# A change to a kernel

A Trainium2 kernel in Tile for eight cores. Each change is traced through the code before it is run; then its result is given, and at the end why.

## The inputs

From the reference program:

~~~python
kernel_name = 'mk_macaron_d1_jaxref_r8_1c05da'
_drawn_inputs = setup_float32
def setup_float32(seed: int=0):
    np.random.seed(seed)
    _w = jnp.asarray
    def _L0_attn_setup():
        import jax, jax.numpy as jnp
        import numpy as np
        LR = 0.001
        def _mlp(params, h):
            W1, b1, W2, b2 = params
            return jax.nn.silu(h @ W1 + b1) @ W2 + b2
        key = jax.random.key(0)
        ks = jax.random.split(key, 6)
        B, S, D = (8, 256, 128)
        sc = 1.0 / np.sqrt(D)
        x = jax.random.normal(ks[0], (B, S, D), dtype=jnp.float32)
        W_Q = jax.random.normal(ks[1], (D, D), dtype=jnp.float32) * sc
        W_KV = jax.random.normal(ks[2], (D, 2 * D), dtype=jnp.float32) * sc
        W1 = jax.random.normal(ks[3], (D, D), dtype=jnp.float32) * sc
        b1 = jnp.zeros((D,), dtype=jnp.float32)
        W2 = jax.random.normal(ks[4], (D, D), dtype=jnp.float32) * sc
        b2 = jnp.zeros((D,), dtype=jnp.float32)
        return {'x': x, 'W_Q': W_Q, 'W_KV': W_KV, 'W1': W1, 'b1': b1, 'W2': W2, 'b2': b2}
    _L0_attn_in = _L0_attn_setup()
    def _L0_ffn_setup():
        import jax, jax.numpy as jnp
        import numpy as np
        TOP_K = 2
        def _mlp(x, w_fc, w_proj):
            return jnp.square(jax.nn.relu(x @ w_fc.T)) @ w_proj.T
        key = jax.random.key(0)
        ks = jax.random.split(key, 6)
        B, S, D, E = (4, 256, 128, 8)
        d_ff = 4 * D
        x = jax.random.normal(ks[0], (B, S, D), dtype=jnp.float32)
        router_w = jax.random.normal(ks[1], (E, D), dtype=jnp.float32) * 0.02
        w_fc = jax.random.normal(ks[2], (E, d_ff, D), dtype=jnp.float32) * 0.02
        w_proj = jax.random.normal(ks[3], (E, D, d_ff), dtype=jnp.float32) * 0.02
        shared_fc = jax.random.normal(ks[4], (d_ff, D), dtype=jnp.float32) * 0.02
        shared_proj = jax.random.normal(ks[5], (D, d_ff), dtype=jnp.float32) * 0.02
        return {'x': x, 'router_w': router_w, 'w_fc': w_fc, 'w_proj': w_proj, 'shared_fc': shared_fc, 'shared_proj': shared_proj}
    _L0_ffn_in = _L0_ffn_setup()
    _d = {'L0_attn_x': _L0_attn_in['x'], 'L0_attn_W_Q': _L0_attn_in['W_Q'], 'L0_attn_W_KV': _L0_attn_in['W_KV'], 'L0_attn_W1': _L0_attn_in['W1'], 'L0_attn_b1': _L0_attn_in['b1'], 'L0_attn_W2': _L0_attn_in['W2'], 'L0_attn_b2': _L0_attn_in['b2'], 'L0_ffn_router_w': _L0_ffn_in['router_w'], 'L0_ffn_w_fc': _L0_ffn_in['w_fc'], 'L0_ffn_w_proj': _L0_ffn_in['w_proj'], 'L0_ffn_shared_fc': _L0_ffn_in['shared_fc'], 'L0_ffn_shared_proj': _L0_ffn_in['shared_proj']}
    _x0 = _d['L0_attn_x']
    _d['L0_attn_x'] = jax.random.normal(jax.random.fold_in(jax.random.key(0), 1), (2, 1024, 128), dtype=_x0.dtype)
    del _x0
    return _d
def setup_float32(seed=0):
    import zlib
    import numpy as np
    out = dict(_drawn_inputs(seed))
    spreads = {'L0_attn_b1': (0.0, 0.1), 'L0_attn_b2': (0.0, 0.1)}
    factors = {'L0_attn_W_KV': 4.576,
     'L0_ffn_router_w': 3.979,
     'L0_ffn_w_fc': 3.785,
     'L0_ffn_w_proj': 3.454}
    for name, (base, spread) in spreads.items():
        noise = np.random.default_rng([zlib.crc32(name.encode()), seed]).standard_normal(out[name].shape)
        drawn = base * np.exp(spread * noise) if base else spread * noise
        out[name] = jnp.asarray(drawn.astype(out[name].dtype))
    for name, factor in factors.items():
        out[name] = (out[name] * factor).astype(out[name].dtype)
    return out
def setup_inputs():
    return {k: jnp.asarray(v).astype(jnp.bfloat16) for k, v in setup_float32(0).items()}
~~~

## The kernel

This version passes the check below. Lines that stand in the diff are not repeated here, as marked.

~~~python
import concourse.bass as bass
import concourse.tile as tile
from concourse import mybir
F32 = mybir.dt.float32
BF = mybir.dt.bfloat16
H16 = mybir.dt.float16
ALU = mybir.AluOpType
ACT = mybir.ActivationFunctionType
AX = mybir.AxisListType
GROUP = [list(range(8))]
G = 0.001 * 2.0 / 256.0
NCH = 16
def input_shard_spec():
    return {"L0_attn_x": (None, ("core_a", "core_b", "hbm"), None)}
def kernel(tc: tile.TileContext, ins: dict, outs: list) -> None:
    nc = tc.nc
    x = ins["L0_attn_x"]
    out = outs[0]
    V, S, P, T = nc.vector, nc.scalar, nc.gpsimd, nc.tensor
    with tc.sbuf_pool(name="const", bufs=1) as cp:
        x_in = cp.tile([128, 2, 128], BF, name="x_in")
        for b in range(2):
            (nc.sync if b == 0 else nc.scalar).dma_start(
                out=x_in[b * 64 : (b + 1) * 64, :, :],
                in_=x[b, :, :].rearrange("(p i) d -> p i d", i=2),
            )
        fcn = cp.tile([128, 9, 4, 128], BF, name="fcn")
        wpn = cp.tile([128, 9, 512], BF, name="wpn")
        nc.sync.dma_start(out=fcn[:, 8], in_=ins["L0_ffn_shared_fc"][:, :].rearrange("(p k) d -> p k d", k=4))
        nc.scalar.dma_start(out=wpn[:, 8], in_=ins["L0_ffn_shared_proj"][:, :])
        rw = cp.tile([8, 128], BF, name="rw")
        nc.scalar.dma_start(out=rw[:], in_=ins["L0_ffn_router_w"][:, :])
        for e in range(0, 8, 2):
            nc.sync.dma_start(
                out=fcn[:, e : e + 2],
                in_=ins["L0_ffn_w_fc"][e : e + 2, :, :].rearrange("e (p k) d -> p e k d", k=4),
            )
            nc.sync.dma_start(
                out=wpn[:, e : e + 2],
                in_=ins["L0_ffn_w_proj"][e : e + 2, :, :].rearrange("e d f -> d e f"),
            )
        wq = cp.tile([128, 128], BF, name="wq")
        wkv = cp.tile([128, 256], BF, name="wkv")
        w1n = cp.tile([128, 128], BF, name="w1n")
        w2n = cp.tile([128, 128], BF, name="w2n")
        brow = cp.tile([1, 2, 128], BF, name="brow")
        nc.sync.dma_start(out=wkv[:], in_=ins["L0_attn_W_KV"][:, :])
        nc.sync.dma_start(out=wq[:], in_=ins["L0_attn_W_Q"][:, :])
        nc.sync.dma_start(out=w1n[:], in_=ins["L0_attn_W1"][:, :])
# ... lines 50 to 82 stand in the diff
            V.tensor_copy(iw[i][:, 0:128], idh[:])
        wt = cp.tile([128, 9, 8, 128], BF, name="wt")
        rwt = cp.tile([128, 8], F32, name="rwt")
        x32 = cp.tile([128, 2, 128], F32, name="x32")
        x1 = cp.tile([128, 2, 128], F32, name="x1")
# ... lines 88 to 98 stand in the diff
            st = sp.tile([128, 2, 6], F32, name=f"st{tagp}")
            mv = sp.tile([128, 2, 2], F32, name=f"mv{tagp}")
            rs = sp.tile([128, 2, 1], F32, name=f"rs{tagp}")
            for i in range(2):
                V.bn_stats(st[:, i, :], src[:, i, :])
            for i in range(2):
                V.bn_aggr(mv[:, i, :], st[:, i, :])
            V.tensor_scalar(rs[:], mv[:, :, 1:2], 1e-5, None, op0=ALU.add)
            P.tensor_tensor(rs[:], rs[:], mhalf[:], op=ALU.pow)
            for i in range(2):
                V.tensor_scalar(dst[:, i, :], src[:, i, :], mv[:, i, 0:1], rs[:, i, :],
                                op0=ALU.subtract, op1=ALU.mult)
        def ffn(src, dst, tagp, load_weights):
            with tc.sbuf_pool(name=f"ffn{tagp}", bufs=1) as sp, tc.sbuf_pool(name=f"ffw{tagp}", bufs=4) as wp, \
                 tc.psum_pool(name=f"ffp{tagp}", bufs=1) as pp:
                order = [8] + list(range(8))
                def prep_w(n):
                    e = order[n]
                    tp = pp.tile([128, 8, 128], BF, tag="tp", bufs=2, name="tp")
                    for k in range(4):
                        T.transpose(tp[:, k, :], fcn[:, e, k, :], idb[:])
                    for k in range(4):
                        T.transpose(tp[:, 4 + k, :], wpn[:, e, k:512:4], idb[:])
                    if n in (3, 6):
                        S.copy(wt[:, e], tp[:])
                    else:
                        V.tensor_copy(wt[:, e], tp[:])
                xes = {}
                h2s = {}
                def pair(m):
                    cb = pp.tile([128, 2, 256], F32, tag="sm", bufs=2, name="cb")
                    for j in range(2):
                        T.matmul(cb[:, j, :], sel[:, 2 * m + j, :], sct[:], start=(j == 0), stop=True,
                                 skip_group_check=True)
                    xe = wp.tile([128, 2, 256], H16, tag="xe", bufs=4, name="xe")
                    V.tensor_tensor(xe[:], cb[:], xt16[:].unsqueeze(1).broadcast_to([128, 2, 256]), op=ALU.mult)
                    xes[2 * m] = xe[:, 0, :]
                    xes[2 * m + 1] = xe[:, 1, :]
                def fc(n):
                    e = order[n]
                    xe = xs16[:] if e == 8 else xes[e]
                    h2 = wp.tile([128, 4, 256], H16, tag="h2", bufs=4, name="h2")
                    h2s[n] = h2
                    for kk in range(2):
                        nb = 2 * n + kk
                        hp = pp.tile([128, 2, 256], F32, tag="hp", bufs=3, name="hp")
                        for k in range(2):
                            T.matmul(hp[:, k, :], wt[:, e, 2 * kk + k, :], xe, start=(k == 0), stop=True,
                                     skip_group_check=True)
                        r = wp.tile([128, 2, 256], H16, tag="r", bufs=4, name="r")
                        if not load_weights and nb in (5, 11):
                            V.tensor_scalar(r[:], hp[:], 0.0, None, op0=ALU.max)
                        else:
                            S.activation(r[:], hp[:], ACT.Relu)
                        eng = P if nb in (2, 4, 7, 9, 12, 14) else V
                        eng.tensor_tensor(h2[:, 2 * kk : 2 * kk + 2, :], r[:], r[:], op=ALU.mult)
                def proj(n):
                    e = order[n]
                    for k in range(4):
                        for i in range(2):
                            T.matmul(yp[:, i, :], h2s[n][:, k, i * 128 : (i + 1) * 128], wt[:, e, 4 + k, :],
                                     start=(n == 0 and k == 0 and i == 0), stop=(n == 8 and k == 3),
                                     skip_group_check=True)
                xn = sp.tile([128, 2, 128], F32, name=f"xn{tagp}")
                layernorm(sp, src, xn, tagp)
                xtp = pp.tile([128, 2, 128], F32, tag="sm", bufs=2, name=f"xtp{tagp}")
                for i in range(2):
                    T.transpose(xtp[:, i, :], xn[:, i, :], id32[:])
                xt32 = sp.tile([128, 256], F32, name=f"xt32{tagp}")
                xt16 = sp.tile([128, 256], H16, name=f"xt16{tagp}")
                xs16 = sp.tile([128, 256], H16, name=f"xs16{tagp}")
                V.tensor_copy(xt32[:], xtp[:].rearrange("p a b -> p (a b)"))
                S.activation(xs16[:], xtp[:].rearrange("p a b -> p (a b)"), ACT.Copy, scale=0.125)
                P.tensor_copy(xt16[:], xt32[:])
                if load_weights:
                    rwp = pp.tile([128, 8], BF, tag="sm", bufs=2, name="rwp")
                    T.transpose(rwp[:], rw[:], idb[:8, :8])
                    V.tensor_copy(rwt[:], rwp[:])
                lgp = pp.tile([128, 2, 8], F32, tag="sm", bufs=2, name=f"lgp{tagp}")
                for i in range(2):
                    T.matmul(lgp[:, i, :], xt32[:, i * 128 : (i + 1) * 128], rwt[:], start=(i == 0), stop=True,
                             skip_group_check=True)
                yp = pp.tile([128, 2, 128], F32, name=f"yp{tagp}")
                lm = sp.tile([128, 2, 16], F32, name=f"lm{tagp}")
                ex = sp.tile([128, 2, 16], F32, name=f"ex{tagp}")
                sq = sp.tile([128, 2, 16], F32, name=f"sq{tagp}")
                mk = sp.tile([128, 2, 8], F32, name=f"mk{tagp}")
                zz = sp.tile([128, 2, 1], F32, name=f"zz{tagp}")
                dn = sp.tile([128, 2, 1], F32, name=f"dn{tagp}")
                sc = sp.tile([128, 2, 8], F32, name=f"sc{tagp}")
                if load_weights:
                    prep_w(0)
                V.tensor_copy(lm[:, :, 0:8], lgp[:])
                for i in range(2):
                    V.max(lm[:, i, 8:16], lm[:, i, 0:8])
                V.tensor_tensor(mk[:], lm[:, :, 0:8], lm[:, :, 9:10].broadcast_to([128, 2, 8]), op=ALU.is_ge)
                V.tensor_tensor(ex[:], lm[:], lm[:, :, 8:9].broadcast_to([128, 2, 16]), op=ALU.subtract)
                S.activation(ex[:], ex[:], ACT.Exp, scale=0.5)
                fc(0)
                V.tensor_tensor(sq[:], ex[:], ex[:], op=ALU.mult)
                V.tensor_reduce(zz[:], sq[:, :, 0:8], axis=AX.X, op=ALU.add)
                V.tensor_tensor(dn[:], sq[:, :, 8:9], sq[:, :, 9:10], op=ALU.add)
                V.scalar_tensor_tensor(dn[:], zz[:], 1e-9, dn[:], op0=ALU.mult, op1=ALU.max)
                V.tensor_scalar(dn[:], dn[:], 64.0, None, op0=ALU.mult)
                P.tensor_tensor(dn[:], dn[:], mhalf[:], op=ALU.pow)
                V.tensor_tensor(mk[:], mk[:], ex[:, :, 0:8], op=ALU.mult)
                if load_weights:
                    prep_w(1)
                    prep_w(2)
                V.tensor_tensor(sc[:], mk[:], dn[:].broadcast_to([128, 2, 8]), op=ALU.mult)
                sctp = pp.tile([8, 2, 128], F32, tag="sm", bufs=2, name=f"sctp{tagp}")
                for i in range(2):
                    T.transpose(sctp[:, i, :], sc[:, i, :], id32[:])
                sct = sp.tile([8, 256], H16, name=f"sct{tagp}")
                V.tensor_copy(sct[:], sctp[:].rearrange("p a b -> p (a b)"))
                pair(0)
                fc(1)
                proj(0)
                for n in range(2, 9):
                    if n % 2 == 0 and n < 8:
                        pair(n // 2)
                    if load_weights and n + 1 < 9:
                        prep_w(n + 1)
                    fc(n)
                    proj(n - 1)
                proj(8)
                V.scalar_tensor_tensor(dst[:], yp[:], 32.0, src[:], op0=ALU.mult, op1=ALU.add)
        V.tensor_copy(x32[:], x_in[:])
        ffn(x32, x1, "a", True)
        with tc.sbuf_pool(name="zs", bufs=1) as sp, tc.psum_pool(name="zp", bufs=1) as pp:
            z16 = sp.tile([128, 2, 128], H16, name="z16")
            layernorm(sp, x1, z16, "z")
            ztp = pp.tile([128, 2, 128], H16, name="ztp")
            for i in range(2):
                T.transpose(ztp[:, i, :], z16[:, i, :], idh[:])
            V.tensor_copy(zt[:].rearrange("d (j i b p) -> d i b j p", j=2, i=2, b=2),
                          ztp[:].rearrange("d i (b j p) -> d i b j p", b=2, j=2))
            S.copy(zq[:], ztp[:].rearrange("p a b -> p (a b)"))
            with tc.collective(replica_groups=GROUP, shared_outs=[zall[:]], sems=1) as cc:
                cc.remote_dma_broadcast_einops(zall[:], zt[:], remote_sem=cc.sems[0], repeat="R p f -> S p R f")
                cc.wait_inc(cc.sems[0], 16, acquire=[zall[:]])
# ... lines 240 to 434 stand in the diff
                         skip_group_check=True)
            V.tensor_tensor(x2[:], xp[:], x1[:], op=ALU.add)
        y = cp.tile([128, 2, 128], BF, name="y")
        ffn(x2, y, "b", False)
        with tc.collective(replica_groups=GROUP, shared_outs=[ygat[:]], sems=1) as cc:
            cc.remote_dma_broadcast_einops(ygat[:], y[:].rearrange("p a b -> p (a b)"), remote_sem=cc.sems[0],
                                           repeat="R p f -> S p R f")
            cc.wait_inc(cc.sems[0], 16, acquire=[ygat[:]])
        for b in range(2):
            (nc.sync if b == 0 else nc.scalar).dma_start(
                out=out[b, :, :].rearrange("(r p i) d -> p r (i d)", i=2, p=64),
                in_=ygat[b * 64 : (b + 1) * 64, :, :],
            )
~~~

## The check

Each version is built for the chip and then run in the instruction-level simulator with its race detector on. The run must end, and the outputs must be finite and agree with the reference within bounds. A version can fail by a data race, a semaphore race, a deadlock, NaN or inf, wrong values, a read of memory that it has not written, or a refusal by the build. The simulator fills memory that was never written with NaN and refuses most reads of bytes that still belong to an earlier tile. Tile gives a tile its slot at its first write; tiles of one tag take their slots in the order in which the code first writes them, while other ready work may be reordered; a deadlock over slots is found when the kernel is built.

## Change 1, to the kernel above

~~~diff
--- before.py
+++ after.py
@@ -50,33 +50,41 @@
         nc.sync.dma_start(out=w2n[:], in_=ins["L0_attn_W2"][:, :])
         nc.sync.dma_start(out=brow[:, 0, :], in_=ins["L0_attn_b1"][:].rearrange("(o d) -> o d", o=1))
         nc.sync.dma_start(out=brow[:, 1, :], in_=ins["L0_attn_b2"][:].rearrange("(o d) -> o d", o=1))
-        maskg = cp.tile([128, 128], F32, name="maskg")
+        maskgx = cp.tile([128, 256], F32, name="maskgx")
         maskh = cp.tile([128, 128], F32, name="maskh")
+        maskq = cp.tile([128, 128], F32, name="maskq")
+        idneg = cp.tile([128, 128], BF, name="idneg")
+        idneg2 = cp.tile([128, 128], BF, name="idneg2")
+        onesneg = cp.tile([1, 128], BF, name="onesneg")
+        onesneg2 = cp.tile([1, 128], BF, name="onesneg2")
         ones16 = cp.tile([128, 128], H16, name="ones16")
         inv128 = cp.tile([128, 128], H16, name="inv128")
         id32 = cp.tile([128, 128], F32, name="id32")
         idb = cp.tile([128, 128], BF, name="idb")
         idh = cp.tile([128, 128], H16, name="idh")
         sel = cp.tile([8, 8, 128], H16, name="sel")
-        onesr = cp.tile([1, 128], BF, name="onesr")
         iw = [cp.tile([128, 256], H16, name=f"iw{i}") for i in range(2)]
         P.memset(id32[:], 1.0)
         P.affine_select(out=id32[:], in_=id32[:], compare_op=ALU.is_equal, fill=0.0, base=0,
                         pattern=[[1, 128]], channel_multiplier=-1)
         V.tensor_copy(idb[:], id32[:])
         V.tensor_copy(idh[:], id32[:])
-        P.memset(maskg[:], -G)
+        P.memset(maskgx[:], -G)
         for g4 in range(4):
-            P.affine_select(out=maskg[g4 * 32 : (g4 + 1) * 32, :], in_=maskg[g4 * 32 : (g4 + 1) * 32, :],
+            P.affine_select(out=maskgx[g4 * 32 : (g4 + 1) * 32, 0:128], in_=maskgx[g4 * 32 : (g4 + 1) * 32, 0:128],
                             compare_op=ALU.is_gt, fill=0.0, base=-(g4 // 2),
                             pattern=[[1, 2], [0, 2], [2, 32]], channel_multiplier=-2)
         P.memset(sel[:], 1.0)
         P.affine_select(out=sel[:], in_=sel[:], compare_op=ALU.is_equal, fill=0.0, base=0,
                         pattern=[[1, 8], [0, 128]], channel_multiplier=-1)
-        V.tensor_scalar(maskh[:], maskg[:], 0.5, None, op0=ALU.mult)
+        V.tensor_scalar(maskh[:], maskgx[:, 0:128], 0.5, None, op0=ALU.mult)
+        V.tensor_scalar(maskq[:], maskgx[:, 0:128], 0.25, None, op0=ALU.mult)
+        V.tensor_scalar(idneg[:], id32[:], -1.0 / G, None, op0=ALU.mult)
+        V.tensor_scalar(idneg2[:], id32[:], -2.0 / G, None, op0=ALU.mult)
+        V.memset(onesneg[:], -1.0 / G)
+        V.memset(onesneg2[:], -2.0 / G)
         V.memset(ones16[:], 1.0)
         V.memset(inv128[:], 1.0 / 128.0)
-        V.memset(onesr[:], 1.0)
         mhalf = cp.tile([128, 2, 1], F32, name="mhalf")
         V.memset(mhalf[:], -0.5)
         for i in range(2):
@@ -88,11 +96,7 @@
         x2 = cp.tile([128, 2, 128], F32, name="x2")
         zt = cp.tile([128, 256], H16, name="zt")
         zq = cp.tile([128, 256], H16, name="zq")
-        b20 = cp.tile([128, 1], F32, name="b20")
         zall = cp.tile([128, 8, 256], H16, name="zall")
-        w1b0 = cp.tile([128, 256], F32, name="w1b0")
-        w2f = cp.tile([128, 128], F32, name="w2f")
-        w2t0 = cp.tile([128, 128], F32, name="w2t0")
         qt = cp.tile([128, 256], H16, name="qt")
         ygat = cp.tile([128, 8, 256], BF, name="ygat")
         def layernorm(sp, src, dst, tagp):
@@ -240,195 +244,336 @@
             qp = pp.tile([128, 256], F32, name="qp")
             T.matmul(qp[:], wq[:], zq[:], start=True, stop=True)
             S.copy(qt[:], qp[:])
-            V.tensor_copy(w1b0[:, 0:128], w1n[:])
-            bp = pp.tile([128, 132], F32, name="bp")
-            T.matmul(bp[:, 0:128], onesr[:], brow[:, 0, :], start=True, stop=True, skip_group_check=True)
-            T.matmul(bp[:, 128:129], brow[:, 1, :], onesr[:, 0:1], start=False, stop=True, skip_group_check=True)
-            V.tensor_copy(w1b0[:, 128:256], bp[:, 0:128])
-            V.tensor_copy(b20[:], bp[:, 128:129])
-            w2tp = pp.tile([128, 128], BF, name="w2tp")
-            T.transpose(w2tp[:], w2n[:], idb[:])
-            V.tensor_copy(w2t0[:, 0:128], w2tp[:])
-            V.tensor_copy(w2f[:], w2n[:])
         with tc.sbuf_pool(name="ss", bufs=2) as sp, tc.psum_pool(name="sps", bufs=1) as pp:
-            w1c = [cp.tile([128, 256], H16, name=f"w1c{i}") for i in range(2)]
-            wcat = [cp.tile([128, 256], H16, name=f"wcat{i}") for i in range(2)]
-            aext = [cp.tile([128, 129], H16, name=f"aext{i}") for i in range(4)]
-            for i in range(4):
-                V.memset(aext[i][:, 128:129], 1.0)
-            u1 = pp.tile([128, 256], F32, name="u1")
-            u2 = pp.tile([128, 264], F32, name="u2")
-            def prework_k(c):
+            aext = [cp.tile([128, 129], H16, name=f"aext{i}") for i in range(2)]
+            for i in range(2):
+                V.memset(aext[i][:, 128:129], 2.0)
+            u = pp.tile([128, 400], F32, name="u")
+            T.matmul(u[:, 0:128], idneg[:], w1n[:], start=True, stop=False, skip_group_check=True)
+            T.matmul(u[:, 128:256], onesneg[:], brow[:, 0, :], start=False, stop=False, skip_group_check=True)
+            T.matmul(u[:, 256:384], w2n[:], idneg2[:], start=False, stop=False, skip_group_check=True)
+            T.matmul(u[:, 384:385], brow[:, 1, :], onesneg2[:, 0:1], start=False, stop=False, skip_group_check=True)
+            ops = []
+            last = {}
+            class Op:
+                __slots__ = ("eng", "dur", "deps", "fn", "prio", "end", "succ", "nd", "seq")
+            def add(eng, dur, fn, reads=(), writes=(), allocs=()):
+                o = Op()
+                o.eng, o.dur, o.fn, o.seq = eng, dur, fn, len(ops)
+                deps = set()
+                for n in reads:
+                    w, r, _ = last[n]
+                    deps.update(w)
+                for n in allocs:
+                    w, r, _ = last.get(n, ([], [], None))
+                    deps.update(w)
+                    deps.update(r)
+                    last[n] = ([o], [], o)
+                for n in writes:
+                    if n not in last:
+                        last[n] = ([], [], None)
+                    w, r, first = last[n]
+                    if first is not None:
+                        deps.add(first)
+                    deps.update(r)
+                    w.append(o)
+                for n in reads:
+                    last[n][1].append(o)
+                deps.discard(o)
+                o.deps = deps
+                ops.append(o)
+            LAT = {"PE": 0.21, "ACT": 0.17, "DVE": 0.14, "POOL": 0.2}
+            MM = 0.06
+            t_ = {}
+            def mm(out, lhsT, rhs, start=False):
+                T.matmul(out, lhsT, rhs, start=start, stop=False, skip_group_check=True)
+            def tl(key, shape, dt, tag, bufs=2):
+                t_[key] = sp.tile(shape, dt, tag=tag, bufs=bufs, name=tag)
+                return t_[key]
+            def pt(key, shape, tag):
+                t_[key] = pp.tile(shape, F32, tag=tag, bufs=1, name=tag)
+                return t_[key]
+            def w1_update(c):
+                def f():
+                    w = tl(("w1", c), [128, 256], H16, "w1")
+                    V.tensor_scalar(w[:], u[:, 0:256], -G, None, op0=ALU.mult)
+                add("DVE", 0.335, f, reads=["u1"], allocs=[f"w1{c % 2}"])
+            def w2_update(c):
+                ix = iw[c % 2]
+                def f():
+                    V.tensor_scalar(ix[:, 128:256], u[:, 256:384], -0.5 * G, None, op0=ALU.mult)
+                add("DVE", 0.2, f, reads=["u2"], allocs=[f"iw{c % 2}"])
+                def f():
+                    b = tl(("b2", c), [128, 1], F32, "b2")
+                    V.tensor_scalar(b[:], u[:, 384:385], -0.5 * G, None, op0=ALU.mult)
+                add("DVE", 0.07, f, reads=["u2"], allocs=[f"b2{c % 2}"])
+                def f():
+                    w = pt(("wx", c), [128, 256], "sb")
+                    mm(w[:], ix[:, 128:256], ix[:], True)
+                add("PE", 2 * MM, f, reads=[f"iw{c % 2}"], allocs=["sb"])
+                def f():
+                    w = tl(("wc", c), [128, 256], H16, "wc")
+                    S.activation(w[:], t_["wx", c][:], ACT.Copy, scale=0.5)
+                add("ACT", 0.264, f, reads=["sb"], allocs=[f"wc{c % 2}"])
+            def pre_k(c):
                 zc = zall[:, c // 2, (c % 2) * 128 : (c % 2) * 128 + 128]
-                kp = pp.tile([128, 256], F32, tag="pre", bufs=1, name="kp")
-                T.matmul(kp[:, 0:128], wkv[:, 0:128], zc, start=True, stop=True, skip_group_check=True)
-                T.matmul(kp[:, 128:256], zc, wkv[:, 0:128], start=False, stop=True, skip_group_check=True)
-                kk = sp.tile([128, 256], H16, tag="kk", bufs=3, name="kk")
-                S.copy(kk[:], kp[:])
-                return dict(kk=kk, zc=zc)
-            def prework_g(pre, prev):
-                kk = pre["kk"]
-                gp = pp.tile([128, 256], F32, tag="pre", bufs=1, name="gp")
-                T.matmul(gp[:, 0:128], kk[:, 0:128], kk[:, 0:128], start=True, stop=True, skip_group_check=True)
-                if prev is not None:
-                    T.matmul(gp[:, 128:256], prev["kk"][:, 0:128], kk[:, 0:128], start=False, stop=True,
-                             skip_group_check=True)
-                gg = sp.tile([128, 128], H16, tag="gg", name="gg")
-                V.scalar_tensor_tensor(gg[:], gp[:, 0:128], 1.0, maskh[:], op0=ALU.add, op1=ALU.mult)
-                pre["gg"] = gg
-                if prev is not None:
-                    gx = sp.tile([128, 128], H16, tag="gx", name="gx")
-                    S.activation(gx[:], gp[:, 128:256], ACT.Copy, scale=-0.5 * G, bias=-0.5 * G)
-                    pre["gx"] = gx
-            def prework_v(pre):
-                vp = pp.tile([128, 128], F32, tag="pre", bufs=1, name="vp")
-                T.matmul(vp[:], wkv[:, 128:256], pre["zc"], start=True, stop=True)
-                pre["vp"] = vp
-            def make_vpt(pre, b2c):
-                vpt = sp.tile([128, 128], H16, tag="vpt", name="vpt")
-                V.tensor_scalar(vpt[:], pre["vp"][:], -1.0, b2c[:], op0=ALU.mult, op1=ALU.add)
-                pre["vpt"] = vpt
-            def h_base(pre, w1, last):
-                kk = pre["kk"]
-                hp = pp.tile([128, 256], F32, tag="hp", bufs=2, name="hp")
-                T.matmul(hp[:, 128:256], kk[:, 0:128], w1[:, 0:128], start=True, stop=False, skip_group_check=True)
-                T.matmul(hp[:, 128:256], inv128[:], w1[:, 128:256], start=False, stop=False, skip_group_check=True)
-                T.matmul(hp[:, 0:128], w1[:, 0:128], kk[:, 0:128], start=False, stop=False, skip_group_check=True)
-                T.matmul(hp[:, 0:128], w1[:, 128:256], inv128[:], start=False, stop=False, skip_group_check=True)
-                pre["hp"] = hp
-            def h_step(hp, g, d):
-                T.matmul(hp[:, 128:256], g[:], d[:], start=False, stop=False, skip_group_check=True)
-                T.matmul(hp[:, 0:128], d[:], g[:], start=False, stop=False, skip_group_check=True)
-            def act_ta(hp, a):
-                tt = sp.tile([128, 128], H16, tag="tt", name="tt")
-                S.activation(tt[:], hp[:, 128:256], ACT.Tanh, scale=0.5)
-                S.activation(a[:, 0:128], hp[:, 128:256], ACT.Silu)
-                t1 = sp.tile([128, 128], H16, tag="t1", name="t1")
-                t2 = sp.tile([128, 128], H16, tag="t2", name="t2")
-                P.tensor_scalar(t1[:], tt[:], 1.0, None, op0=ALU.add)
-                V.tensor_scalar(t2[:], tt[:], -1.0, 1.0, op0=ALU.mult, op1=ALU.add)
-                return t1, t2
-            def act_at(hp):
-                at = sp.tile([128, 128], H16, tag="at", name="at")
-                S.activation(at[:], hp[:, 0:128], ACT.Silu)
-                return at
-            def slope(a, t1, t2):
-                qq = sp.tile([128, 128], H16, tag="qq", name="qq")
-                s2 = sp.tile([128, 128], H16, tag="s2", name="s2")
-                V.tensor_tensor(qq[:], a[:, 0:128], t2[:], op=ALU.mult)
-                V.tensor_tensor(s2[:], qq[:], t1[:], op=ALU.add)
-                return s2
-            for i in range(2):
-                V.tensor_copy(w1c[i][:], w1b0[:])
-            V.tensor_copy(iw[0][:, 128:256], w2t0[:])
-            V.tensor_copy(wcat[0][:, 0:128], w2f[:])
-            w22 = pp.tile([128, 128], F32, tag="pq", bufs=1, name="w22")
-            T.matmul(w22[:], iw[0][:, 128:256], iw[0][:, 128:256], start=True, stop=True)
-            V.tensor_copy(wcat[0][:, 128:256], w22[:])
-            pre = prework_k(0)
-            prework_g(pre, None)
-            prework_v(pre)
-            make_vpt(pre, b20)
-            h_base(pre, w1c[0], False)
-            prev = None
-            dprev = None
+                def f():
+                    kp = pt(("kp", c), [128, 256], "sa")
+                    mm(kp[:, 0:128], wkv[:, 0:128], zc, True)
+                    mm(kp[:, 128:256], zc, wkv[:, 0:128])
+                add("PE", 2 * MM, f, allocs=["sa"])
+                def f():
+                    kk = tl(("kk", c), [128, 256], H16, "kk", 3)
+                    KCOPY(kk[:], t_["kp", c][:])
+                add(*KENG, f, reads=["sa"], allocs=[f"kk{c % 3}"])
+            def pre_g(c):
+                def f():
+                    gp = pt(("gp", c), [128, 256], "sa")
+                    kk = t_["kk", c]
+                    mm(gp[:, 0:128], kk[:, 0:128], kk[:, 0:128], True)
+                    if c:
+                        mm(gp[:, 128:256], t_["kk", c - 1][:, 0:128], kk[:, 0:128])
+                add("PE", 2 * MM, f, reads=[f"kk{c % 3}"] + ([f"kk{(c - 1) % 3}"] if c else []), allocs=["sa"])
+                n = 256 if c else 128
+                def f():
+                    g = tl(("gg", c), [128, 256], H16, "gg")
+                    V.scalar_tensor_tensor(g[:, 0:n], t_["gp", c][:, 0:n], 1.0, maskgx[:, 0:n], op0=ALU.add, op1=ALU.mult)
+                add("DVE", 0.335, f, reads=["sa"], allocs=[f"gg{c % 2}"])
+            def pre_v(c):
+                zc = zall[:, c // 2, (c % 2) * 128 : (c % 2) * 128 + 128]
+                def f():
+                    vp = pt(("vp", c), [128, 128], "sa")
+                    mm(vp[:], wkv[:, 128:256], zc, True)
+                add("PE", MM, f, allocs=["sa"])
+                def f():
+                    v = tl(("v", c), [128, 128], H16, "v")
+                    S.activation(v[:], t_["vp", c][:], ACT.Identity, scale=-1.0, bias=t_["b2", c][:])
+                add("ACT", 0.158, f, reads=["sa", f"b2{c % 2}"], allocs=[f"v{c % 2}"])
+            def h_base(c):
+                def f():
+                    ht = pt(("ht", c), [128, 128], "ht")
+                    kk, w1 = t_["kk", c], t_["w1", c]
+                    mm(ht[:], w1[:, 0:128], kk[:, 0:128], True)
+                    mm(ht[:], w1[:, 128:256], inv128[:])
+                add("PE", 2 * MM, f, reads=[f"kk{c % 3}", f"w1{c % 2}"], allocs=["ht"])
+                def f():
+                    h = pt(("h", c), [128, 128], "h")
+                    kk, w1 = t_["kk", c], t_["w1", c]
+                    mm(h[:], kk[:, 0:128], w1[:, 0:128], True)
+                    mm(h[:], inv128[:], w1[:, 128:256])
+                add("PE", 2 * MM, f, reads=[f"kk{c % 3}", f"w1{c % 2}"], allocs=["h"])
+            def h_step(c, g0, dkey, dname):
+                def f():
+                    mm(t_["ht", c][:], t_[dkey][:], t_["gg", c][:, g0 : g0 + 128])
+                add("PE", MM, f, reads=[dname, f"gg{c % 2}"], writes=["ht"])
+                def f():
+                    mm(t_["h", c][:], t_["gg", c][:, g0 : g0 + 128], t_[dkey][:])
+                add("PE", MM, f, reads=[dname, f"gg{c % 2}"], writes=["h"])
+            def acts(c, n):
+                def f():
+                    t = tl(("tt", c, n), [128, 128], F32, "tt")
+                    S.activation(t[:], t_["ht", c][:], ACT.Tanh, scale=0.5)
+                add("ACT", 0.158, f, reads=["ht"], allocs=[f"tt{n}"])
+                def f():
+                    s = tl(("s", c, n), [128, 128], H16, "s")
+                    S.activation(s[:], t_["h", c][:], ACT.Derivative_silu)
+                add("ACT", 0.158, f, reads=["h"], allocs=[f"s{n}"])
+                def f():
+                    a = tl(("at", c, n), [128, 128], H16, "at")
+                    V.scalar_tensor_tensor(a[:], t_["tt", c, n][:], 1.0, t_["ht", c][:], op0=ALU.add, op1=ALU.mult)
+                add("DVE", 0.2, f, reads=["ht", f"tt{n}"], allocs=[f"at{n}"])
+            def a_token(c, n):
+                def f():
+                    a = pt(("ap", c, n), [128, 128], "sb")
+                    mm(a[:], t_["at", c, n][:], idh[:], True)
+                add("PE", MM, f, reads=[f"at{n}"], allocs=["sb"])
+                def f():
+                    ACOPY(aext[n][:, 0:128], t_["ap", c, n][:])
+                add(*AENG, f, reads=["sb"], allocs=[f"a{n}"])
+            def u1_add(c, dkey, dname):
+                def f():
+                    mm(u[:, 0:128], t_["kk", c][:, 128:256], t_[dkey][:])
+                    mm(u[:, 128:256], ones16[:], t_[dkey][:])
+                add("PE", 2 * MM, f, reads=[f"kk{c % 3}", dname], writes=["u1"])
+            def kcopy_pool(o, i):
+                P.tensor_copy(o, i)
+            KCOPY, KENG = kcopy_pool, ("POOL", 0.35)
+            ACOPY, AENG = kcopy_pool, ("POOL", 0.25)
+            add("PE", 0.0, lambda: None, allocs=["u1", "u2"])
+            w1_update(0)
+            w1_update(1)
+            w2_update(0)
+            pre_k(0)
+            pre_g(0)
+            pre_v(0)
+            h_base(0)
+            for c in range(NCH):
+                i, j = c % 2, (c + 1) % 2
+                ixn, wcn, vn = f"iw{i}", f"wc{i}", f"v{i}"
+                ix = iw[i]
+                acts(c, 0)
+                def f(c=c, ix=ix):
+                    fb = pt(("fb", c, 0), [128, 128], "fb")
+                    mm(fb[:], t_["v", c][:], ix[:, 128:256], True)
+                add("PE", MM, f, reads=[vn, ixn], allocs=["fb"])
+                def f(c=c):
+                    mm(t_["fb", c, 0][:], t_["at", c, 0][:], t_["wc", c][:, 128:256])
+                add("PE", MM, f, reads=["at0", wcn], writes=["fb"])
+                def f(c=c):
+                    pq = pt(("pq", c), [128, 256], "pq")
+                    mm(pq[:, 0:128], t_["at", c, 0][:], t_["at", c, 0][:], True)
+                add("PE", MM, f, reads=["at0"], allocs=["pq"])
+                def f(c=c, ix=ix):
+                    ea = pt(("ea", c, 0), [128, 256], "ea")
+                    mm(ea[:], t_["v", c][:], ix[:], True)
+                add("PE", 2 * MM, f, reads=[vn, ixn], allocs=["ea"])
+                def f(c=c):
+                    mm(t_["ea", c, 0][:], t_["at", c, 0][:], t_["wc", c][:])
+                add("PE", 2 * MM, f, reads=["at0", wcn], writes=["ea"])
+                def f(c=c, ix=ix):
+                    pq = t_["pq", c]
+                    mm(pq[:, 128:256], ix[:, 0:128], t_["v", c][:])
+                    mm(pq[:, 128:256], t_["wc", c][:, 0:128], t_["at", c, 0][:])
+                add("PE", 2 * MM, f, reads=["at0", wcn, vn], writes=["pq"])
+                def f(c=c):
+                    d = tl(("d", c, 0), [128, 128], H16, "d")
+                    V.tensor_tensor(d[:], t_["fb", c, 0][:], t_["s", c, 0][:], op=ALU.mult)
+                add("DVE", 0.2, f, reads=["fb", "s0"], allocs=["d0"])
+                h_step(c, 0, ("d", c, 0), "d0")
+                def f(c=c):
+                    l = tl(("l", c), [128, 128], H16, "l")
+                    V.scalar_tensor_tensor(l[:], t_["pq", c][:, 0:128], 4.0, maskq[:], op0=ALU.add, op1=ALU.mult)
+                add("DVE", 0.2, f, reads=["pq"], allocs=["l"])
+                def f(c=c):
+                    e = tl(("et", c), [128, 128], H16, "et")
+                    V.tensor_copy(e[:], t_["pq", c][:, 128:256])
+                add("DVE", 0.2, f, reads=["pq"], allocs=["et"])
+                def f(c=c):
+                    e = tl(("ef0", c), [128, 256], H16, "ef0")
+                    S.copy(e[:], t_["ea", c, 0][:])
+                add("ACT", 0.264, f, reads=["ea"], allocs=["ef0"])
+                def f(c=c):
+                    q = pt(("eq", c), [128, 128], "pq")
+                    mm(q[:], t_["et", c][:], t_["et", c][:], True)
+                add("PE", MM, f, reads=["et"], allocs=["pq"])
+                def f(c=c):
+                    m = tl(("m", c), [128, 128], H16, "m")
+                    V.tensor_tensor(m[:], t_["eq", c][:], maskh[:], op=ALU.mult)
+                add("DVE", 0.2, f, reads=["pq"], allocs=["m"])
+                def f(c=c):
+                    mm(t_["ea", c, 0][:], t_["l", c][:], t_["ef0", c][:])
+                add("PE", 2 * MM, f, reads=["l", "ef0"], writes=["ea"])
+                def f(c=c):
+                    e = tl(("ef1", c), [128, 256], H16, "ef1")
+                    S.copy(e[:], t_["ea", c, 0][:])
+                add("ACT", 0.264, f, reads=["ea"], allocs=["ef1"])
+                a_token(c, 0)
+                if c and c < NCH - 1:
+                    u1_add(c - 1, ("d", c - 1, 1), f"d1{j}")
+                    w1_update(c + 1)
+                elif c:
+                    u1_add(c - 1, ("d", c - 1, 1), f"d1{j}")
+                if c < NCH - 1:
+                    pre_k(c + 1)
+                    pre_g(c + 1)
+                acts(c, 1)
+                def f(c=c, ix=ix):
+                    fb = pt(("fb", c, 1), [128, 128], "fb")
+                    mm(fb[:], t_["v", c][:], ix[:, 128:256], True)
+                add("PE", MM, f, reads=[vn, ixn], allocs=["fb"])
+                def f(c=c):
+                    mm(t_["fb", c, 1][:], t_["m", c][:], aext[0][:, 0:128])
+                add("PE", MM, f, reads=["m", "a0"], writes=["fb"])
+                def f(c=c):
+                    mm(t_["fb", c, 1][:], t_["l", c][:], t_["ef1", c][:, 128:256])
+                add("PE", MM, f, reads=["l", "ef1"], writes=["fb"])
+                def f(c=c):
+                    mm(t_["fb", c, 1][:], t_["at", c, 1][:], t_["wc", c][:, 128:256])
+                add("PE", MM, f, reads=["at1", wcn], writes=["fb"])
+                def f(c=c, ix=ix):
+                    ea = pt(("ea", c, 1), [128, 128], "ea")
+                    mm(ea[:], t_["v", c][:], ix[:, 0:128], True)
+                add("PE", MM, f, reads=[vn], allocs=["ea"])
+                def f(c=c):
+                    mm(t_["ea", c, 1][:], t_["l", c][:], t_["ef1", c][:, 0:128])
+                add("PE", MM, f, reads=["l", "ef1"], writes=["ea"])
+                def f(c=c):
+                    mm(t_["ea", c, 1][:], t_["at", c, 1][:], t_["wc", c][:, 0:128])
+                add("PE", MM, f, reads=["at1", wcn], writes=["ea"])
+                def f(c=c):
+                    d = tl(("d", c, 1), [128, 128], H16, "d1", 2)
+                    V.tensor_tensor(d[:], t_["fb", c, 1][:], t_["s", c, 1][:], op=ALU.mult)
+                add("DVE", 0.2, f, reads=["fb", "s1"], allocs=[f"d1{i}"])
+                def f(c=c):
+                    e = tl(("e1", c), [128, 128], H16, "e1")
+                    S.copy(e[:], t_["ea", c, 1][:])
+                add("ACT", 0.158, f, reads=["ea"], allocs=["e1"])
+                a_token(c, 1)
+                if c < NCH - 1:
+                    h_base(c + 1)
+                    h_step(c + 1, 128, ("d", c, 1), f"d1{i}")
+                def f(c=c):
+                    mm(u[:, 256:385], t_["e1", c][:], aext[1][:])
+                add("PE", MM, f, reads=["e1", "a1"], writes=["u2"])
+                w2_update(c + 1)
+                if c < NCH - 1:
+                    pre_v(c + 1)
+            u1_add(NCH - 1, ("d", NCH - 1, 1), f"d1{(NCH - 1) % 2}")
+            w1_update(NCH)
+            for o in ops:
+                o.succ = []
+            for o in ops:
+                for d in o.deps:
+                    d.succ.append(o)
+            for o in reversed(ops):
+                o.prio = o.dur + max([LAT[o.eng] * (s.eng != o.eng or o.eng != "PE") + s.prio for s in o.succ], default=0.0)
+                o.nd = len(o.deps)
+            free = dict.fromkeys(LAT, 0.0)
+            ready = {e: [] for e in LAT}
+            def arrival(o):
+                return max([d.end + (0.0 if d.eng == o.eng == "PE" else LAT[d.eng]) for d in o.deps], default=0.0)
+            for o in ops:
+                if not o.nd:
+                    ready[o.eng].append((0.0, o))
+            plan = []
+            while any(ready.values()):
+                best = None
+                for e, lst in ready.items():
+                    if not lst:
+                        continue
+                    est = [(max(free[e], t), o) for t, o in lst]
+                    fin = min(t + o.dur for t, o in est)
+                    t, o = max(((t, o) for t, o in est if t < fin + 1e-6), key=lambda p: (p[1].prio, -p[1].seq))
+                    if best is None or t < best[0]:
+                        best = (t, o)
+                t, o = best
+                ready[o.eng] = [p for p in ready[o.eng] if p[1] is not o]
+                o.end = t + o.dur
+                free[o.eng] = o.end
+                plan.append((t, o.seq, o))
+                for s in o.succ:
+                    s.nd -= 1
+                    if not s.nd:
+                        ready[s.eng].append((arrival(s), s))
+            plan.sort(key=lambda p: (p[0], p[1]))
+            done = set()
             with tc.manual_schedule(engines={mybir.EngineType.PE, mybir.EngineType.Activation,
                                              mybir.EngineType.DVE, mybir.EngineType.Pool}):
-                for c in range(NCH):
-                    w2, i_ = wcat[c % 2], iw[c % 2]
-                    a0, a1 = aext[(2 * c) % 4], aext[(2 * c + 1) % 4]
-                    hp, gg, vpt = pre["hp"], pre["gg"], pre["vpt"]
-                    t1, t2 = act_ta(hp, a0)
-                    at = act_at(hp)
-                    s2 = slope(a0, t1, t2)
-                    fb = pp.tile([128, 128], F32, tag="fb", bufs=1, name="fb")
-                    ea = pp.tile([128, 384], F32, tag="ea", bufs=1, name="ea")
-                    T.matmul(fb[:], vpt[:], i_[:, 128:256], start=True, stop=False)
-                    T.matmul(ea[:, 0:256], vpt[:], i_[:], start=True, stop=False, skip_group_check=True)
-                    T.matmul(ea[:, 256:384], i_[:, 0:128], vpt[:], start=False, stop=False, skip_group_check=True)
-                    if prev is not None:
-                        T.matmul(u1[:, 0:128], prev["kk"][:, 128:256], dprev[:], start=(c == 1), stop=False,
-                                 skip_group_check=True)
-                        T.matmul(u1[:, 128:256], ones16[:], dprev[:], start=False, stop=False, skip_group_check=True)
-                    T.matmul(fb[:], at[:], w2[:, 128:256], start=False, stop=True)
-                    pq = pp.tile([128, 128], F32, tag="pq", bufs=1, name="pq")
-                    T.matmul(pq[:], at[:], at[:], start=True, stop=True)
-                    T.matmul(ea[:, 0:256], at[:], w2[:], start=False, stop=False, skip_group_check=True)
-                    T.matmul(ea[:, 256:384], w2[:, 0:128], at[:], start=False, stop=False, skip_group_check=True)
-                    ef0 = sp.tile([128, 384], H16, tag="ef0", name="ef0")
-                    S.copy(ef0[:], ea[:])
-                    d0 = sp.tile([128, 128], H16, tag="d0", name="d0")
-                    V.tensor_tensor(d0[:], fb[:], s2[:], op=ALU.mult)
-                    h_step(hp, gg, d0)
-                    l0 = sp.tile([128, 128], H16, tag="l0", name="l0")
-                    V.scalar_tensor_tensor(l0[:], pq[:], 1.0, maskg[:], op0=ALU.add, op1=ALU.mult)
-                    eq = pp.tile([128, 128], F32, tag="pq", bufs=1, name="eq")
-                    T.matmul(eq[:], ef0[:, 256:384], ef0[:, 256:384], start=True, stop=True)
-                    T.matmul(ea[:, 0:256], l0[:], ef0[:, 0:256], start=False, stop=True, skip_group_check=True)
-                    if prev is not None and c < NCH - 1:
-                        w1n_ = w1c[(c + 1) % 2]
-                        V.scalar_tensor_tensor(w1n_[:], u1[:], -0.5 * G, w1b0[:], op0=ALU.mult, op1=ALU.add)
-                    m0 = sp.tile([128, 128], H16, tag="m0", name="m0")
-                    V.tensor_tensor(m0[:], eq[:], maskg[:], op=ALU.mult)
-                    nxt = None
-                    if c < NCH - 1:
-                        nxt = prework_k(c + 1)
-                    t1, t2 = act_ta(hp, a1)
-                    ef1 = sp.tile([128, 256], H16, tag="ef1", name="ef1")
-                    S.copy(ef1[:], ea[:, 0:256])
-                    at1 = act_at(hp)
-                    s2 = slope(a1, t1, t2)
-                    fb = pp.tile([128, 128], F32, tag="fb", bufs=1, name="fb")
-                    ea = pp.tile([128, 384], F32, tag="ea", bufs=1, name="ea")
-                    T.matmul(fb[:], vpt[:], i_[:, 128:256], start=True, stop=False)
-                    T.matmul(fb[:], m0[:], a0[:, 0:128], start=False, stop=False)
-                    T.matmul(fb[:], l0[:], ef1[:, 128:256], start=False, stop=False)
-                    T.matmul(ea[:, 0:128], vpt[:], i_[:, 0:128], start=True, stop=False, skip_group_check=True)
-                    T.matmul(ea[:, 0:128], l0[:], ef1[:, 0:128], start=False, stop=False, skip_group_check=True)
-                    if nxt is not None:
-                        prework_g(nxt, pre)
-                    T.matmul(ea[:, 0:128], at1[:], w2[:, 0:128], start=False, stop=True, skip_group_check=True)
-                    T.matmul(fb[:], at1[:], w2[:, 128:256], start=False, stop=True)
-                    e1 = sp.tile([128, 128], H16, tag="e1", name="e1")
-                    S.copy(e1[:], ea[:, 0:128])
-                    d1 = sp.tile([128, 128], H16, tag="d1", name="d1")
-                    V.tensor_tensor(d1[:], fb[:], s2[:], op=ALU.mult)
-                    if nxt is not None:
-                        h_base(nxt, w1c[(c + 1) % 2], False)
-                        prework_v(nxt)
-                        h_step(nxt["hp"], nxt["gx"], d1)
-                    else:
-                        T.matmul(u1[:, 0:128], pre["kk"][:, 128:256], d1[:], start=False, stop=True,
-                                 skip_group_check=True)
-                        T.matmul(u1[:, 128:256], ones16[:], d1[:], start=False, stop=True, skip_group_check=True)
-                    T.matmul(u2[:, 128:257], e1[:], a1[:], start=(c == 0), stop=False, skip_group_check=True)
-                    T.matmul(u2[:, 0:128], a1[:, 0:128], e1[:], start=False, stop=False, skip_group_check=True)
-                    w2x, ix = wcat[(c + 1) % 2], iw[(c + 1) % 2]
-                    b2c = sp.tile([128, 1], F32, tag="b2c", name="b2c")
-                    V.scalar_tensor_tensor(ix[:, 128:256], u2[:, 128:256], -G, w2t0[:], op0=ALU.mult, op1=ALU.add)
-                    V.scalar_tensor_tensor(b2c[:], u2[:, 256:257], -G, b20[:], op0=ALU.mult, op1=ALU.add)
-                    if nxt is not None:
-                        w22 = pp.tile([128, 128], F32, tag="pq", bufs=1, name="w22")
-                        T.matmul(w22[:], ix[:, 128:256], ix[:, 128:256], start=True, stop=True)
-                        make_vpt(nxt, b2c)
-                    V.scalar_tensor_tensor(w2x[:, 0:128], u2[:, 0:128], -G, w2f[:], op0=ALU.mult, op1=ALU.add)
-                    if nxt is not None:
-                        V.tensor_copy(w2x[:, 128:256], w22[:])
-                    prev, dprev = pre, d1
-                    pre = nxt
-            w1 = w1c[NCH % 2]
-            V.scalar_tensor_tensor(w1[:], u1[:], -0.5 * G, w1b0[:], op0=ALU.mult, op1=ALU.add)
-            w2 = wcat[NCH % 2]
-            hq = pp.tile([128, 256], F32, tag="hp", bufs=2, name="hq")
-            T.matmul(hq[:], w1[:, 0:128], qt[:], start=True, stop=False, skip_group_check=True)
+                for _, _, o in plan:
+                    o.fn()
+            w1, w2, b2c = t_["w1", NCH], t_["wc", NCH], t_["b2", NCH]
+            hq = pp.tile([128, 256], F32, tag="ea", bufs=1, name="hq")
+            T.matmul(hq[:], w1[:, 0:128], qt[:], start=True, stop=True, skip_group_check=True)
             for i in range(2):
                 T.matmul(hq[:, i * 128 : (i + 1) * 128], w1[:, 128:256], inv128[:], start=False, stop=True,
                          skip_group_check=True)
+            tq = sp.tile([128, 256], F32, tag="tq", bufs=1, name="tq")
             aq = sp.tile([128, 256], H16, tag="aq", bufs=1, name="aq")
-            S.activation(aq[:], hq[:], ACT.Silu)
+            S.activation(tq[:], hq[:], ACT.Tanh, scale=0.5)
+            V.scalar_tensor_tensor(aq[:], tq[:], 1.0, hq[:], op0=ALU.add, op1=ALU.mult)
             b2t = sp.tile([128, 128], H16, tag="b2t", bufs=1, name="b2t")
             V.tensor_scalar(b2t[:], ones16[:], b2c[:], None, op0=ALU.mult)
-            xp = pp.tile([128, 2, 128], F32, tag="ea", bufs=1, name="xp")
+            xp = pp.tile([128, 2, 128], F32, tag="pq", bufs=1, name="xp")
             for i in range(2):
                 T.matmul(xp[:, i, :], b2t[:], idh[:], start=(i == 0), stop=False, skip_group_check=True)
                 T.matmul(xp[:, i, :], aq[:, i * 128 : (i + 1) * 128], w2[:, 0:128], start=False, stop=True,
~~~

### Trace

1. Hunks in diff order.
- Constants: `maskg` becomes the left half of `maskgx` [128,256] F32. `maskq`, `idneg`, `idneg2`, `onesneg` and `onesneg2` are added, and `onesr` goes.
- `b20`, `w1b0`, `w2f` and `w2t0` are removed.
- Preparation block: the bias matmuls, the `w2n` transpose and their copies go. One PSUM tile `u` [128,400] F32 is seeded by four matmuls.
- Chunk loop: it is rewritten as `add(...)` closures, list-scheduled in Python and called in plan order under `tc.manual_schedule`. PSUM tags are `sa`, `sb`, `ht`, `h`, `fb`, `ea`, `pq`, each with bufs=1, plus `u`.
- `KCOPY` and `ACOPY` bind copies to the Pool engine.
- Tail: `hq` moves to tag `ea`, `xp` to tag `pq`, and silu becomes tanh plus one Vector op.

2. Constants. `P.memset(maskgx[:], -G)` fills both halves. The `affine_select` calls touch only columns 0:128, so columns 128:256 stay -G for the cross-chunk Gram. Each `affine_select` pattern counts 2*2*32 = 128 elements, which matches the slice. `maskh` and `maskq` are 0.5 and 0.25 of the masked half. G = 7.8125e-6, so 1/G = 128000 = 125*1024 and 2/G = 256000 = 125*2048. Both need seven significant bits and are exact in bf16. Nothing is wrong here.

3. Removed names. Do any uses of `onesr`, `w1b0`, `b20`, `w2f`, `w2t0` or `maskg` survive? The printed after-lines show none. The diff covers every line from the preparation block to the `x2` add except a short run before `qp`, which is not printed and so not judged.

4. Seeding of `u`. The first matmul has `start=True` and the other three `start=False`, on disjoint columns 0:128, 128:256, 256:384 and 384:385. The row is 400*4 = 1600 B, which is one bank. The Trainium skill's PSUM page says that the starting matmul clears the bits of the whole bank, and that a later matmul overwrites where the bit is clear. So the four seeds land cleanly and later `start=False` matmuls add to them. Operands are bf16 with bf16. Column 384 has `brow[:,1,:]` as lhsT [1,128] and rhs [1,1], giving [128,1]. Written.

5. Scales. `w1 = -G * u`, with seed -W1/G, returns W1. `ix[:,128:256] = -0.5*G*u`, with seed -2*W2^T/G, returns W2^T. `at = (tanh(h/2)+1)*h` is twice silu, so the token copy is doubled and the ones column is 2.0. The u2 growth is thus 2*e*a, and -0.5*G gives -G*e*a. `wc` is halved by `scale=0.5`, cancelling the doubled `at`. `l = (pq+4)*maskq`, with pq = 4*a*a, gives (a*a+1)*maskg. `m` uses `maskh` against the doubled token copy. The old `s2` was twice the slope beside `maskh`; now `Derivative_silu` sits beside the full mask, which agrees. In the tail, `aq` is doubled and `w2` is the halved `wc`. The algebra matches throughout.

6. PSUM space. `u` plus `sa`, `sb`, `ht`, `h`, `fb`, `ea`, `pq` is eight tiles. The widest, [128,256] F32, is 1024 B, so eight banks of eight. It fits if earlier pools are closed, and the earlier `with` blocks have ended.

7. Slots and plan order. Could the plan emit a tile before the readers of its slot's previous holder? `add` puts previous writers and readers of an `allocs` name into `deps`. An op enters `ready` only when `nd` is zero, and its start time is not earlier than its dependencies' ends. The sort by time and sequence therefore puts consumers of the old tile before the new first write. First trip: c=0 has `pre_k(0)` taking `sa`, then `pre_g(0)` and `pre_v(0)` in turn, each waiting on the last copy out. Middle trip c=7: `kk1`, next chunk `kk2`, and `kk1` recurs at c=10 under bufs=3. Last trip c=15: `w1_update(16)` comes after the final `u1_add`, and `w2_update(16)` makes `wc` and `b2` for the tail. `l`, `et`, `m`, `ef0`, `ef1` and `e1` have two slots but one tracked name, which is stricter than needed. No cycle appears.

8. Operand legality, engine by engine. `V.scalar_tensor_tensor(a[:], tt, 1.0, ht)` has one PSUM tensor (`ht`) and one SBUF tensor (`tt`), within the limit of one PSUM tensor input. `d` takes `fb` from PSUM and `s` from SBUF. `m` takes `eq` and `maskh`. `gg` takes `gp` and `maskgx`. `v` is a Scalar activation with a [128,1] SBUF bias. `aq` takes `tq` from SBUF and `hq` from PSUM. All are admissible.

9. The Pool copies. The binding reads `def kcopy_pool(o, i): P.tensor_copy(o, i)`, then `KCOPY, KENG = kcopy_pool, ("POOL", 0.35)` and `ACOPY, AENG = kcopy_pool, ("POOL", 0.25)`, with `P = nc.gpsimd`. What is `i`? In `pre_k` the call is `KCOPY(kk[:], t_["kp", c][:])`, where `kp = pt(("kp", c), [128, 256], "sa")`. `pt` does `pp.tile(shape, F32, ...)`, and `pp` is `tc.psum_pool(name="sps", bufs=1)`. The source is PSUM. In `a_token` the source `t_["ap", c, n]` is also from `pt`, tag `sb`.
At c=0 this is the first copy in the plan after the kp matmuls; it repeats for all 16 chunks, and the token copy runs twice per chunk. No later assignment rebinds either name before `pre_k(0)` and the loop. The closures look `KCOPY` up when called, and the only binding is the Pool one. The replaced code used `S.copy(kk[:], kp[:])` on the Scalar engine, which may read PSUM. The Trainium skill's PSUM page states that GpSimd cannot touch PSUM, and that any GpSimd op with a PSUM operand fails the back end's verifier. `P.tensor_copy` names the engine explicitly, so no automatic choice moves it elsewhere.

10. Other Pool instructions. The `P.tensor_tensor` uses in `ffn` and `layernorm` and `P.tensor_copy(xt16[:], xt32[:])` have SBUF operands only. The fault is confined to `kcopy_pool`.

11. Tail. `hq` takes `ea` after the last `e1` copy, and `xp` takes `pq` after the last `m`. The `start=False` matmuls into `hq` follow a start that covers all 256 columns. The tail closes.

12. Weighing. The scales, slots, banks and seeds hold on the printed lines. One fault is certain on every schedule: 16 `kp` copies and 32 `ap` copies are Pool instructions with a PSUM source, which the hardware cannot perform. It is met at build, ahead of any simulated run. The forecast is a refusal by the build.

Verdict before the run: the build refuses it (chance of passing: 3 in 100).

### Result

The version was refused by the build.

~~~text
ValueError: I-596 (InstTensorCopy): ins[0], tensor 'sa_590', is in PSUM, which the Pool engine (nc.gpsimd) cannot read or write, and the compiler refuses it. Issue this instruction on nc.vector or nc.scalar, or give it a tensor in SBUF
~~~

## Trying a fix

Step 9 found this fault. The message's `ins[0]`, `sa_590`, is the tag `sa` tile that `KCOPY` reads through `P.tensor_copy`. `ACOPY` makes the same slip on tag `sb`. Both bindings need an engine that reads PSUM, with matching plan entries.

~~~diff
--- before.py
+++ after.py
@@ -396,8 +396,6 @@
                     mm(u[:, 128:256], ones16[:], t_[dkey][:])
                 add("PE", 2 * MM, f, reads=[f"kk{c % 3}", dname], writes=["u1"])
-            def kcopy_pool(o, i):
-                P.tensor_copy(o, i)
-            KCOPY, KENG = kcopy_pool, ("POOL", 0.35)
-            ACOPY, AENG = kcopy_pool, ("POOL", 0.25)
+            KCOPY, KENG = S.copy, ("ACT", 0.264)
+            ACOPY, AENG = V.tensor_copy, ("DVE", 0.2)
             add("PE", 0.0, lambda: None, allocs=["u1", "u2"])
             w1_update(0)
~~~

All 16 `kp` copies go to Scalar and all 32 `ap` copies to Vector, so no Pool instruction in the chunk loop touches PSUM. The plan is recomputed, but its dependencies still keep every reader ahead of its slot's next tile. PSUM stays at eight banks and the scales are unchanged. The main risk is a fault the refusal hid, above all in `ACT.Derivative_silu`, which the passing kernel did not use in its printed lines. Chance of passing: 80 in 100.

The patched version passed the check.

The run shows that the version passes with both bindings off Pool. The message names only the `sa` copy and both bindings were changed at once, so that `ACOPY` too had to leave Pool follows from the same rule and its PSUM source, not from a separate run. Nothing was run on a chip. The patch cures the fault for the check, and on its printed lines no Pool PSUM operand remains. It gives up the change's use of Pool for the `kp` and `ap` copies, which now queue on Scalar and Vector. The forecast's worry over `ACT.Derivative_silu` did not come true in the simulator.

## Why change 1 failed

The rule is that a Pool instruction may have no PSUM operand, as the Trainium skill's PSUM page states. Before the change, `S.copy(kk[:], kp[:])` read PSUM on Scalar, and the token-major activation was written by a Scalar `ACT.Silu`, so no Pool instruction met a PSUM tile here.

On a chip. The build refuses this version, so no program exists and nothing reaches a chip.

The trace in hindsight. The forecast was right, and by the real cause. Step 9 decided it: it followed `i` from `kcopy_pool` through `pt` to `pp`. The counts in step 12 hold: 16 `kp` copies and 32 `ap` copies.

Step 3 is false where it says "except a short run before `qp`, which is not printed". The marker covers lines 240 to 434, and the hunk prints exactly those 195 lines, beginning with `qp`. Nothing is missing there, so surviving uses of the removed names can be ruled out.

Step 6 is false in "The widest, [128,256] F32, is 1024 B". The widest is `u`, [128,400] F32, at 1600 B, as step 4 had it. It still fits one bank, so eight tiles take eight banks.

The patched version keeps the scales, the slots and the seeds of `u`, and it passed, which bears out the conclusions of steps 4 to 7 in the simulator.

To carry over. When a change rebinds a copy to another engine through a helper or alias, follow each call's operands back to the pool that allocated them. A Pool instruction with any operand from a PSUM pool is refused.
